# Re-pipelining the layer-0 loop: post-processing of earlier row pairs, the adjacency turn and the later layer norm are moved to new places on all compute engines

A Trainium2 kernel in raw Bass, reviewed for correctness before it was run.

## The reference

~~~python
import numpy as np
import jax
import jax.numpy as jnp
def _softmax(x, axis=-1):
    return jax.nn.softmax(x, axis=axis)
def _gelu(x):
    return jax.nn.gelu(x, approximate=True)
def _silu(x):
    return jax.nn.silu(x)
def _sigmoid(x):
    return jax.nn.sigmoid(x)
def _layernorm(x, axis=-1, eps=1e-05):
    m = jnp.mean(x, axis=axis, keepdims=True)
    v = jnp.var(x, axis=axis, keepdims=True)
    return (x - m) / jnp.sqrt(v + eps)
def _scatter_add(tgt, idx, src, axis=0):
    return tgt.at[idx].add(src)
def _segment_sum(src, seg, n):
    return jax.ops.segment_sum(src, seg, n)
kernel_name = 'mk_adj_preln_d2_adj_r2_2b9f6e'
def setup_inputs(seed: int=0):
    np.random.seed(seed)
    _w = jnp.asarray
    def _rec_inputs():
        import jax
        import jax.numpy as jnp
        _gk = jax.random.key(seed)
        x = -0.0005963 + 1.001 * jax.random.normal(jax.random.fold_in(_gk, 1), (3327, 256), jnp.float32)
        _a = jax.random.bernoulli(jax.random.fold_in(_gk, 2), 0.00480914, (3327, 3327))
        _a = jnp.logical_or(_a, jnp.swapaxes(_a, -1, -2))
        _a = jnp.logical_or(_a, jnp.eye(3327, dtype=bool))
        _af = _a.astype(jnp.float32)
        adj = _af
        return (x, adj)
    x, adj = _rec_inputs()
    def _L0_gnn_setup():
        import jax, jax.numpy as jnp
        import numpy as np
        N = 3072
        D_IN = 256
        D_OUT = 256
        DENSITY = 0.005
        key = jax.random.key(seed)
        ks = jax.random.split(key, 12)
        x = jax.random.normal(ks[0], (N, D_IN), dtype=jnp.float32)
        adj_a = (jax.random.uniform(ks[1], (N, N)) < DENSITY).astype(jnp.float32)
        adj_b = (jax.random.uniform(ks[2], (N, N)) < DENSITY).astype(jnp.float32)
        W_sa = jax.random.normal(ks[3], (D_IN, D_OUT), dtype=jnp.float32) * (1.414 / np.sqrt(D_IN + D_OUT))
        a_sa = jax.random.normal(ks[4], (1, 2 * D_OUT), dtype=jnp.float32) * (1.414 / np.sqrt(1 + 2 * D_OUT))
        stdv = 1.0 / np.sqrt(D_OUT)
        W_gcnb = jax.random.uniform(ks[5], (D_IN, D_OUT), minval=-stdv, maxval=stdv, dtype=jnp.float32)
        b_gcnb = jax.random.uniform(ks[6], (D_OUT,), minval=-stdv, maxval=stdv, dtype=jnp.float32)
        s = 1.0 / np.sqrt(2 * D_IN)
        Wa = jax.random.uniform(ks[7], (1, 2 * D_IN), minval=-s, maxval=s, dtype=jnp.float32)
        ba = jax.random.uniform(ks[8], (1,), minval=-s, maxval=s, dtype=jnp.float32)
        Wb = jax.random.uniform(ks[9], (1, 2 * D_IN), minval=-s, maxval=s, dtype=jnp.float32)
        bb = jax.random.uniform(ks[10], (1,), minval=-s, maxval=s, dtype=jnp.float32)
        return {'x': x, 'adj_a': adj_a, 'adj_b': adj_b, 'W_sa': W_sa, 'a_sa': a_sa, 'W_gcnb': W_gcnb, 'b_gcnb': b_gcnb, 'Wa': Wa, 'ba': ba, 'Wb': Wb, 'bb': bb}
    _L0_gnn_all = _L0_gnn_setup()
    _L0_gnn_in = {k: v for k, v in _L0_gnn_all.items() if k in ('W_sa', 'a_sa', 'W_gcnb', 'b_gcnb', 'Wa', 'ba', 'Wb', 'bb')}
    del _L0_gnn_all
    def _L1_gnn_setup():
        import jax, jax.numpy as jnp
        import numpy as np
        N = 8192
        D_IN = 256
        D_OUT = 256
        AVG_DEG = 32.0
        key = jax.random.key(seed)
        k1, k2, k3, k4 = jax.random.split(key, 4)
        p = AVG_DEG / N
        adjacency = (jax.random.uniform(k1, (N, N)) < p).astype(jnp.float32)
        adjacency = jnp.maximum(adjacency, adjacency.T)
        node_degree = jnp.sum(adjacency, axis=1, keepdims=True) + 1.0
        x = jax.random.normal(k2, (N, D_IN), dtype=jnp.float32)
        W = jax.random.normal(k3, (D_IN, D_OUT), dtype=jnp.float32) * (1.0 / np.sqrt(D_IN))
        b = jax.random.normal(k4, (D_OUT,), dtype=jnp.float32) * 0.01
        return {'x': x, 'adjacency': adjacency, 'node_degree': node_degree, 'W': W, 'b': b}
    _L1_gnn_all = _L1_gnn_setup()
    _L1_gnn_in = {k: v for k, v in _L1_gnn_all.items() if k in ('W', 'b')}
    del _L1_gnn_all
    return {'x': x, 'adj': adj, 'L0_gnn_W_sa': _L0_gnn_in['W_sa'], 'L0_gnn_a_sa': _L0_gnn_in['a_sa'], 'L0_gnn_W_gcnb': _L0_gnn_in['W_gcnb'], 'L0_gnn_b_gcnb': _L0_gnn_in['b_gcnb'], 'L0_gnn_Wa': _L0_gnn_in['Wa'], 'L0_gnn_ba': _L0_gnn_in['ba'], 'L0_gnn_Wb': _L0_gnn_in['Wb'], 'L0_gnn_bb': _L0_gnn_in['bb'], 'L1_gnn_W': _L1_gnn_in['W'], 'L1_gnn_b': _L1_gnn_in['b']}
def reference(x, adj, L0_gnn_W_sa, L0_gnn_a_sa, L0_gnn_W_gcnb, L0_gnn_b_gcnb, L0_gnn_Wa, L0_gnn_ba, L0_gnn_Wb, L0_gnn_bb, L1_gnn_W, L1_gnn_b):
    import jax
    import jax.numpy as jnp
    def _L0_gnn_ref(x, adj_a, adj_b, W_sa, a_sa, W_gcnb, b_gcnb, Wa, ba, Wb, bb):
        import jax, jax.numpy as jnp
        import numpy as np
        N = 3072
        D_IN = 256
        D_OUT = 256
        DENSITY = 0.005
        type_sum_a = adj_a @ x
        type_sum_b = adj_b @ x
        attn_a = jax.nn.sigmoid(jnp.concatenate([type_sum_a, x], axis=1) @ Wa.T + ba)
        attn_b = jax.nn.sigmoid(jnp.concatenate([type_sum_b, x], axis=1) @ Wb.T + bb)
        h = x @ W_sa
        Hd = h.shape[1]
        s_left = h @ a_sa[0, :Hd]
        s_right = h @ a_sa[0, Hd:]
        scores = s_left[:, None] + s_right[None, :]
        e = jnp.where(adj_a != 0, jnp.exp(-jax.nn.leaky_relu(scores, 0.01)), 0.0)
        attn = e / (jnp.sum(e, axis=1, keepdims=True) + 1e-05)
        x_a = attn @ h
        x_b = adj_b @ (x @ W_gcnb) + b_gcnb
        return jax.nn.sigmoid(attn_a * x_a + attn_b * x_b)
    def _L1_gnn_ref(x, adjacency, node_degree, W, b):
        import jax, jax.numpy as jnp
        import numpy as np
        N = 8192
        D_IN = 256
        D_OUT = 256
        AVG_DEG = 32.0
        n = adjacency.shape[0]
        a_hat = adjacency + jnp.eye(n, dtype=adjacency.dtype)
        dinv = jax.lax.rsqrt(node_degree)
        a_norm = dinv * a_hat * dinv
        pooled = a_norm @ x + x
        return jax.nn.relu(pooled @ W + b)
    deg = jnp.maximum((adj != 0).astype(jnp.float32).sum(-1), 1.0)
    h = jnp.maximum(_layernorm(x, axis=-1), 0.0)
    x = x + _L0_gnn_ref(h, adj, adj, L0_gnn_W_sa, L0_gnn_a_sa, L0_gnn_W_gcnb, L0_gnn_b_gcnb, L0_gnn_Wa, L0_gnn_ba, L0_gnn_Wb, L0_gnn_bb)
    h = jnp.maximum(_layernorm(x, axis=-1), 0.0)
    x = x + _L1_gnn_ref(h, adj, deg[..., None], L1_gnn_W, L1_gnn_b)
    return x
_drawn_inputs = setup_inputs
def setup_inputs(seed=0):
    import zlib
    import numpy as np
    out = dict(_drawn_inputs(seed))
    spreads = {}
    factors = {'L0_gnn_W_sa': 29.143,
     'L0_gnn_a_sa': 60.307,
     'L0_gnn_b_gcnb': 52.572,
     'L0_gnn_Wa': 4.933,
     'L1_gnn_b': 8.0}
    for name, (base, spread) in spreads.items():
        noise = np.random.default_rng([zlib.crc32(name.encode()), seed]).standard_normal(out[name].shape)
        drawn = base * np.exp(spread * noise) if base else spread * noise
        out[name] = jnp.asarray(drawn.astype(out[name].dtype))
    for name, factor in factors.items():
        out[name] = (out[name] * factor).astype(out[name].dtype)
    return out
~~~

## The kernel before

This version passed the check below.

~~~python
from contextlib import ExitStack
import concourse.bass as bass
from concourse import mybir
F32 = mybir.dt.float32
F16 = mybir.dt.float16
BF16 = mybir.dt.bfloat16
U32 = mybir.dt.uint32
ALU = mybir.AluOpType
ACT = mybir.ActivationFunctionType
P = 128
QUAD = 32
LN_EPS = 1e-5
SUM_EPS = 1e-5
SLOPE = 0.01
def gnn_kernel(nc, x, adj, W_sa, a_sa, W_g, b_g, Wa, ba, Wb, bb, W1, b1, out):
    N, D = x.shape
    PAIRS = -(-N // (2 * P))
    TILES = 2 * PAIRS
    QN = TILES * QUAD
    HALVES = D // P
    HW = D + 2
    ones_col = D
    GROUPS = [(0, 4), (4, 8), (8, PAIRS)]
    AGROUPS = [(0, 4), (4, 8), (8, PAIRS)]
    with ExitStack() as ctx:
        def sb(name, shape, dt=F32):
            return ctx.enter_context(nc.sbuf_tensor(name, shape, dt))
        def ps(name):
            return ctx.enter_context(nc.psum_tensor(name, [P, 512], F32))
        def sem(name):
            return ctx.enter_context(nc.semaphore(name))
        adjT_store = nc.dram_tensor("adjT_store", [PAIRS, P, PAIRS * 256], U32, kind="Internal").ap()
        xs = sb("xs", [P, TILES, D])
        h1 = [sb(f"h1_{l}", [P, TILES, HW], F16) for l in range(2)]
        h2 = [sb(f"h2_{l}", [P, TILES, D], F16) for l in range(2)]
        stage = sb("stage", [P, 2, 4, QN], BF16)
        adjT = sb("adjT", [P, PAIRS, 2, P, 2], BF16)
        Z = sb("Z", [P, PAIRS, 2, 2 * P])
        E2 = sb("E2", [P, PAIRS, 2, 2 * P], BF16)
        sl = sb("sl", [P, TILES * P])
        slp = sb("slp", [P, 2 * P])
        srw = sb("srw", [P, TILES, 4])
        sr99 = sb("sr99", [P, TILES])
        vr = sb("vr", [P, TILES])
        el = sb("el", [P, TILES])
        mv = sb("mv", [P, 2, 2, 2])
        bst = sb("bst", [P, 2, 2, 6])
        ve = sb("ve", [P, 2, 2])
        rstd = sb("rstd", [P, 2, 2])
        nmr = sb("nmr", [P, 2, 2])
        mhalf = sb("mhalf", [P, 2])
        lneps = sb("lneps", [P, 2])
        hf = sb("hf", [P, 2, 2, D])
        hT = sb("hT", [P, 2, HALVES, 2 * P])
        ident = sb("ident", [P, P])
        wsa = sb("wsa", [P, HALVES, D])
        wg = sb("wg", [P, HALVES, HW])
        w1 = sb("w1", [P, HALVES, D])
        w4 = sb("w4", [P, HALVES, 4])
        wlrep = sb("wlrep", [P, HALVES, P])
        ones = sb("ones", [P, P])
        arep = sb("arep", [P, 2 * D])
        prod = sb("prod", [P, D])
        bias4 = sb("bias4", [P, 2, 4])
        bgrep = sb("bgrep", [P, D])
        b1rep = sb("b1rep", [P, D])
        Th = sb("Th", [P, 2, HW])
        AE = sb("AE", [P, 2, D])
        TTa = sb("TTa", [P, 2, HALVES, P])
        TTe = sb("TTe", [P, 2, HALVES, P])
        degm = sb("degm", [P, 2])
        dr = sb("dr", [P, TILES])
        drp = sb("drp", [P, 2])
        ssum = sb("ssum", [P, 2])
        rs = sb("rs", [P, 2])
        zg = sb("zg", [P, 2, 2])
        eg = sb("eg", [P, 2, 2])
        eg1 = sb("eg1", [P, 2, 2])
        gate = sb("gate", [P, 2, 2])
        ub = sb("ub", [P, 2, D])
        wm = sb("wm", [P, 2, D])
        wx = sb("wx", [P, 2, D])
        hp = sb("hp", [P, 2, D])
        osb = sb("osb", [P, 2, D])
        accE = [ps("accE0"), ps("accE1")]
        accA = [ps("accA0"), ps("accA1")]
        tp = ps("tp")
        dB = [ps("dB0"), ps("dB1")]
        dA = ps("dA")
        x_in = [sem(f"x_in{g}") for g in range(len(GROUPS))]
        w_in = sem("w_in")
        pads = sem("pads")
        consts = sem("consts")
        id0 = sem("id0")
        wprep = sem("wprep")
        wchain = sem("wchain")
        stats = [sem(f"stats_{l}") for l in range(2)]
        bnr = [sem(f"bnr_{l}") for l in range(2)]
        vplus = [sem(f"vplus_{l}") for l in range(2)]
        rstd_ok = [sem(f"rstd_ok_{l}") for l in range(2)]
        nmr_ok = [sem(f"nmr_ok_{l}") for l in range(2)]
        hf_ok = [sem(f"hf_ok_{l}") for l in range(2)]
        h1_ok = [sem(f"h1_ok_{l}") for l in range(2)]
        h2_ok = sem("h2_ok")
        hT_ps = sem("hT_ps")
        hT_ok = sem("hT_ok")
        proj = sem("proj")
        srw_ok = sem("srw_ok")
        sl_ok = sem("sl_ok")
        adj_in = sem("adj_in")
        tr_done = sem("tr_done")
        stored = sem("stored")
        a_done = sem("a_done")
        slp_ok = sem("slp_ok")
        vr_ok = sem("vr_ok")
        sr99_ok = sem("sr99_ok")
        pl_ok = sem("pl_ok")
        exp_ok = sem("exp_ok")
        mask_ok = sem("mask_ok")
        e2_ok = sem("e2_ok")
        unit_done = sem("unit_done")
        th_ok = sem("th_ok")
        deg_c = sem("deg_c")
        deg_ok = sem("deg_ok")
        tp_w = sem("tp_w")
        tp_ev = sem("tp_ev")
        db_ok = sem("db_ok")
        da_ok = sem("da_ok")
        rs_c = sem("rs_c")
        rs_ok = sem("rs_ok")
        ae_ok = sem("ae_ok")
        zg_ok = sem("zg_ok")
        eg_ok = sem("eg_ok")
        gate_c = sem("gate_c")
        gate_ok = sem("gate_ok")
        ub_ok = sem("ub_ok")
        wm_c = sem("wm_c")
        wm_ok = sem("wm_ok")
        wx_ok = sem("wx_ok")
        x1_c = sem("x1_c")
        x1_ok = sem("x1_ok")
        adj_ld = [sem(f"adj_ld{g}") for g in range(len(AGROUPS))]
        grp_done = [sem(f"grp_done{g}") for g in range(len(AGROUPS))]
        hp_ok = sem("hp_ok")
        pt_c = sem("pt_c")
        pool_ok = sem("pool_ok")
        drp_ok = sem("drp_ok")
        l1t_w = sem("l1t_w")
        l1t_ev = sem("l1t_ev")
        l1d_ok = sem("l1d_ok")
        ob_c = sem("ob_c")
        o_ok = sem("o_ok")
        o_out = sem("o_out")
        N_WDMA = 14
        block = ctx.enter_context(nc.Block())
        @block.sync
        def _(sp):
            sp.wait_ge(pads, 2)
            for g, (u0, u1) in enumerate(GROUPS):
                for b in range(4):
                    full = u1 if (b < 3 or u1 < PAIRS) else PAIRS - 1
                    src = bass.AP(x.tensor, (QN * b + 64 * u0) * D,
                                  [[2 * D, QUAD], [64 * D, full - u0], [1, 2 * D]])
                    dst = xs[32 * b:32 * b + 32, 2 * u0:2 * full, :].rearrange("p (u v) d -> p u (v d)", v=2)
                    sp.dma_start(dst, src).then_inc(x_in[g], 16)
                    if full < u1:
                        r0 = QN * b + 64 * full
                        src = bass.AP(x.tensor, r0 * D, [[2 * D, QUAD - 1], [1, 2 * D]])
                        dst = xs[96:96 + QUAD - 1, 2 * full:2 * u1, :].rearrange("p v d -> p (v d)")
                        sp.dma_start(dst, src).then_inc(x_in[g], 16)
                        src = bass.AP(x.tensor, (N - 1) * D, [[D, 1], [1, D]])
                        sp.dma_start(xs[P - 1:P, 2 * full, :], src).then_inc(x_in[g], 16)
            with sp.Fori(0, PAIRS) as q:
                sp.wait_ge(tr_done, q + 1)
                sp.dma_start(adjT_store[bass.ds(q, 1)].rearrange("a p n -> p (a n)"),
                             adjT[:].rearrange("p u e i v -> p (u e i v)").bitcast(U32)).then_inc(stored, 16)
            sp.wait_ge(stored, 16 * PAIRS)
            def load_pair(q):
                for g, (u0, u1) in enumerate(AGROUPS):
                    yield g, (adjT[:, u0:u1].rearrange("p u e i v -> p (u e i v)").bitcast(U32),
                              adjT_store[bass.ds(q, 1), :, 256 * u0:256 * u1].rearrange("a p n -> p (a n)"))
            sp.wait_ge(mask_ok, PAIRS * PAIRS)
            sp.wait_ge(a_done, TILES)
            for g, (dst, src) in load_pair(0):
                sp.dma_start(dst, src).then_inc(adj_ld[g], 16)
            with sp.Fori(0, PAIRS - 1) as q:
                for g, (dst, src) in load_pair(q + 1):
                    sp.wait_ge(grp_done[g], q + 1)
                    sp.dma_start(dst, src).then_inc(adj_ld[g], 16)
        @block.gpsimd
        def _(pool):
            pool.memset(ident[:], 0.0).then_inc(id0, 1)
            pool.memset(ones[:], 1.0).then_inc(consts, 1)
            pool.memset(mhalf[:], -0.5).then_inc(consts, 1)
            pool.memset(lneps[:], LN_EPS).then_inc(consts, 1)
            for l in range(2):
                pool.memset(h1[l][:, :, ones_col:HW], 1.0).then_inc(consts, 1)
            pool.wait_ge(id0, 1)
            pool.affine_select(out=ident[:], in_=ident[:], compare_op=ALU.not_equal, fill=1.0, base=0,
                               pattern=[[-1, P]], channel_multiplier=1).then_inc(consts, 1)
            def load_adj(q, last=False):
                n = 0
                for b in range(4):
                    w = QN if b < 3 else QN - 1
                    for e in range(2):
                        short = last and e == 1
                        base = q * (64 * N) + (e * N + QN * b)
                        dst = stage[32 * b:32 * b + 32, e]
                        src = bass.AP(adj.tensor, base, [[2 * N, QUAD], [QN * N, 3 if short else 4], [1, w]])
                        pool.dma_start(dst[:, 0:3 if short else 4, 0:w], src).then_inc(adj_in, 16)
                        n += 1
                        if short:
                            src = bass.AP(adj.tensor, base + 3 * QN * N, [[2 * N, QUAD - 1], [1, w]])
                            pool.dma_start(dst[0:QUAD - 1, 3, 0:w], src).then_inc(adj_in, 16)
                            n += 1
                return n
            def inv_std(i, par, l):
                pool.wait_ge(stats[l], i + 1)
                pool.tensor_tensor(ve[:, par], mv[:, par, :, 1], lneps[:], ALU.add).then_inc(vplus[l], 1)
                pool.wait_ge(vplus[l], i + 1)
                if l:
                    pool.wait_ge(h2_ok, PAIRS + i)
                elif i >= 2:
                    pool.wait_ge(hf_ok[0], 2 * (i - 1))
                pool.tensor_tensor(rstd[:, par], ve[:, par], mhalf[:], ALU.pow).then_inc(rstd_ok[l], 1)
            def first_part(i, par, l, dst):
                pool.wait_ge(hf_ok[l], 2 * i + 2)
                pool.tensor_copy(dst, hf[:, par]).then_inc(h1_ok[l], 1)
            def later_h(q):
                inv_std(q, 0, 1)
                first_part(q, 0, 1, h1[1][:, bass.ds(2 * q, 2), 0:D])
            pool.wait_ge(pads, 1)
            load_adj(0)
            pool.wait_ge(consts, 6)
            for i in range(PAIRS + 2):
                if i < PAIRS:
                    inv_std(i, i % 2, 0)
                if i >= 2:
                    first_part(i - 2, i % 2, 0, h1[0][:, 2 * (i - 2):2 * (i - 1), 0:D])
            pool.wait_ge(tr_done, 1)
            load_adj(1)
            with pool.Fori(0, PAIRS - 3) as q:
                pool.wait_ge(tr_done, q + 2)
                load_adj(q + 2)
                later_h(q)
            pool.wait_ge(tr_done, PAIRS - 1)
            pool.memset(stage[:, 1, 3, :], 0.0).then_inc(pads, 1)
            pool.wait_ge(pads, 3)
            load_adj(PAIRS - 1, last=True)
            later_h(PAIRS - 3)
            later_h(PAIRS - 2)
            later_h(PAIRS - 1)
            def self_h(q):
                pool.tensor_tensor(hp[:], h1[1][:, bass.ds(2 * q, 2), 0:D], h2[1][:, bass.ds(2 * q, 2), :],
                                   ALU.add).then_inc(hp_ok, 1)
            pool.wait_ge(h2_ok, 2 * PAIRS)
            self_h(0)
            with pool.Fori(0, PAIRS - 1) as q:
                pool.wait_ge(pool_ok, 2 * q + 2)
                self_h(q + 1)
        @block.scalar
        def _(act):
            def wdma(dst, src, scattered=False):
                act.dma_start(dst, src, allow_slow_non_contiguous=scattered).then_inc(w_in, 16)
            rep = lambda t, off, n: bass.AP(t.tensor, off, [[0, P], [1, n]])
            wdma(wsa[:], W_sa.rearrange("(h p) o -> p h o", p=P))
            wdma(arep[:], rep(a_sa, 0, 2 * D))
            for k, w in enumerate((Wa, Wb)):
                wdma(w4[:, :, 1 + k], w[0, D:2 * D].rearrange("(h p) -> p h", p=P), True)
                wdma(wg[:, :, D + k], w[0, 0:D].rearrange("(h p) -> p h", p=P), True)
            wdma(wg[:, :, 0:D], W_g.rearrange("(h p) o -> p h o", p=P))
            wdma(bgrep[:], rep(b_g, 0, D))
            for e in range(2):
                wdma(bias4[:, e, 1:2], rep(ba, 0, 1))
                wdma(bias4[:, e, 2:3], rep(bb, 0, 1))
            wdma(w1[:], W1.rearrange("(h p) o -> p h o", p=P))
            wdma(b1rep[:], rep(b1, 0, D))
            def norm(i, par, l, src):
                if l:
                    act.wait_ge(hT_ps, PAIRS)
                act.wait_ge(nmr_ok[l], i + 1)
                for e in range(2):
                    act.activation(hf[:, par, e], src[:, e], ACT.Relu, bias=nmr[:, par, e:e + 1],
                                   scale=rstd[:, par, e:e + 1]).then_inc(hf_ok[l], 1)
            for i in range(PAIRS + 2):
                if i < PAIRS:
                    act.wait_ge(x_in[[g for g, (a, b) in enumerate(GROUPS) if a <= i < b][0]],
                                16 * (4 if i < GROUPS[-1][0] else 6))
                    if i >= 2:
                        act.wait_ge(h2_ok, i - 1)
                        act.wait_ge(hT_ps, i - 1)
                    norm(i, i % 2, 0, xs[:, 2 * i:2 * i + 2])
                j = i - 1
                if 0 <= j < PAIRS:
                    act.wait_ge(hT_ps, j + 1)
                    if j >= 2:
                        act.wait_ge(proj, 2 * (j - 1))
                    act.activation(hT[:, j % 2], [tp, dA][j % 2][:].rearrange("p (h n) -> p h n", h=HALVES),
                                   ACT.Copy).then_inc(hT_ok, 1)
                j = i - 2
                if 0 <= j < PAIRS:
                    act.wait_ge(proj, 2 * j + 2)
                    act.activation(sl[:, 2 * P * j:2 * P * (j + 1)], dB[j % 2][:, 0:2 * P],
                                   ACT.Copy).then_inc(sl_ok, 1)
            act.wait_ge(sl_ok, PAIRS)
            act.wait_ge(srw_ok, PAIRS)
            act.activation(vr[:], srw[:, :, 0], ACT.Exp, scale=-SLOPE).then_inc(vr_ok, 1)
            act.activation(el[:], srw[:, :, 3], ACT.Exp, scale=SLOPE).then_inc(vr_ok, 1)
            act.wait_ge(sr99_ok, 1)
            def leaky(m, u, fresh):
                if not fresh:
                    act.wait_ge(unit_done, (m - 1) * PAIRS + (u + 1))
                for v in range(2):
                    t = 2 * u + v
                    ins = act.activation(Z[:, u, v], slp[:], ACT.Relu, bias=sr99[:, t:t + 1], scale=1.0 - SLOPE)
                ins.then_inc(pl_ok, 1)
            def expo(m, u):
                act.wait_ge(pl_ok, m * PAIRS + (u + 1))
                act.activation(Z[:, u], Z[:, u], ACT.Exp, scale=-1.0).then_inc(exp_ok, 1)
            def sums_out(m):
                for e in range(2):
                    act.wait_ge(a_done, 2 * m + (e + 1))
                    if e == 0:
                        act.wait_ge(deg_ok, m)
                        act.wait_ge(tp_w, 2 * m)
                    act.activation(Th[:, e, 0:D + 1], accA[e][:, 0:D + 1], ACT.Copy).then_inc(th_ok, 1)
            def turned_a(m):
                act.wait_ge(tp_w, 2 * m + 1)
                act.wait_ge(db_ok, m)
                act.activation(TTa[:].rearrange("p e h i -> p (e h i)"), tp[:], ACT.Copy).then_inc(tp_ev, 1)
            def attn_out(q):
                act.wait_ge(rs_ok, q + 1)
                for e in range(2):
                    act.activation(AE[:, e], accE[e][:, 0:D], ACT.Copy, scale=rs[:, e:e + 1]).then_inc(ae_ok, 1)
            def turned_e(q):
                act.wait_ge(tp_w, 2 * q + 2)
                act.activation(TTe[:].rearrange("p e h i -> p (e h i)"), tp[:], ACT.Copy).then_inc(tp_ev, 1)
            def gate_exp(q):
                act.wait_ge(zg_ok, q + 1)
                act.activation(eg[:], zg[:], ACT.Exp, scale=-1.0).then_inc(eg_ok, 1)
            def gated_b(q):
                act.wait_ge(gate_ok, q + 1)
                act.wait_ge(db_ok, q + 1)
                for e in range(2):
                    act.activation(ub[:, e], dB[e][:, 0:D], ACT.Copy, scale=gate[:, e, 1:2]).then_inc(ub_ok, 1)
            def half_tanh(q):
                act.wait_ge(wm_ok, 2 * q + 2)
                act.activation(wx[:], wm[:], ACT.Tanh, scale=0.5).then_inc(wx_ok, 1)
            def norm_later(q):
                act.wait_ge(x1_ok, q + 1)
                act.wait_ge(h2_ok, PAIRS + q)
                norm(q, 0, 1, xs[:, bass.ds(2 * q, 2)])
            def layer0(m, q):
                act.activation(slp[:], sl[:, bass.ds(m * (2 * P), 2 * P)], ACT.Copy).then_inc(slp_ok, 1)
                act.wait_ge(slp_ok, m + 1)
                for u in range(PAIRS + 1):
                    if u < PAIRS:
                        leaky(m, u, q is None)
                    if u >= 1:
                        expo(m, u - 1)
                    if q is not None:
                        if u == 3:
                            gate_exp(q)
                            attn_out(q)
                        if u == 5:
                            gated_b(q)
                        if u == 7:
                            turned_e(q)
                        if u == 10:
                            half_tanh(q)
                        if u == 13:
                            norm_later(q)
                    if u == 9:
                        sums_out(m)
                    if u == 12:
                        turned_a(m)
            layer0(0, None)
            with act.Fori(0, PAIRS - 1) as q:
                layer0(q + 1, q)
            last = PAIRS - 1
            attn_out(last)
            gate_exp(last)
            turned_e(last)
            gated_b(last)
            half_tanh(last)
            norm_later(last)
            def turned_p(q):
                act.wait_ge(l1t_w, q + 1)
                act.activation(TTa[:].rearrange("p e h i -> p (e h i)"), tp[:], ACT.Copy).then_inc(l1t_ev, 1)
            def store_out(q, rows=QUAD):
                for b in range(4):
                    k = rows if b == 3 else QUAD
                    dst = bass.AP(out.tensor, (QN * b) * D + q * (64 * D), [[2 * D, k], [1, 2 * D]])
                    act.dma_start(dst, osb[32 * b:32 * b + k].rearrange("p e d -> p (e d)")).then_inc(o_out, 16)
            turned_p(0)
            with act.Fori(0, PAIRS - 1) as q:
                act.wait_ge(o_ok, q + 1)
                store_out(q)
                turned_p(q + 1)
            act.wait_ge(o_ok, PAIRS)
            store_out(PAIRS - 1, QUAD - 1)
            dst = bass.AP(out.tensor, (N - 1) * D, [[D, 1], [1, D]])
            act.dma_start(dst, osb[P - 1:P, 0, :]).then_inc(o_out, 16)
            act.wait_ge(o_out, 64 * PAIRS + 16)
        @block.tensor
        def _(pe):
            def transposes(dst, src):
                for e in range(2):
                    for h in range(HALVES):
                        ins = pe.transpose(dst[:, (e * HALVES + h) * P:(e * HALVES + h + 1) * P],
                                           src[:, e, h * P:(h + 1) * P], ident[:])
                return ins
            def adj_tile(u, v, e, l, first, last):
                w = adjT[:, u, e, :, v]
                t = 2 * u + v
                pe.matmul(accA[e][:, 0:D + 1], w, h1[l][:, t, 0:D + 1], start=first, stop=False)
                return pe.matmul(accA[e][:, 0:D], w, h2[l][:, t, :], start=False, stop=last)
            pe.wait_ge(consts, 6)
            for i in range(PAIRS + 3):
                if i < PAIRS:
                    pe.wait_ge(hf_ok[0], 2 * i + 2)
                    if i >= 2:
                        pe.wait_ge(hT_ok, i - 1)
                    dst = [tp, dA][i % 2]
                    for h in range(HALVES):
                        for e in range(2):
                            ins = pe.transpose(dst[:, (2 * h + e) * P:(2 * h + e + 1) * P],
                                               hf[:, i % 2, e, h * P:(h + 1) * P], ident[:])
                    ins.then_inc(hT_ps, 1)
                j = i - 1
                if 0 <= j < PAIRS:
                    if j == 0:
                        pe.wait_ge(wprep, 1)
                    pe.wait_ge(hT_ok, j + 1)
                    if j >= 2:
                        pe.wait_ge(srw_ok, j - 1)
                        pe.wait_ge(sl_ok, j - 1)
                    for e in range(2):
                        for h in range(HALVES):
                            ins = pe.matmul(accE[j % 2][:, 4 * e:4 * e + 4], hT[:, j % 2, h, e * P:(e + 1) * P],
                                            w4[:, h, :], start=(h == 0), stop=(h == HALVES - 1))
                    ins.then_inc(proj, 1)
                    for h in range(HALVES):
                        ins = pe.matmul(dB[j % 2][:, 0:2 * P], wlrep[:, h, :], hT[:, j % 2, h, :],
                                        start=(h == 0), stop=(h == HALVES - 1))
                    ins.then_inc(proj, 1)
                j = i - 3
                if 0 <= j < PAIRS:
                    if j == 0:
                        pe.wait_ge(tr_done, 1)
                    pe.wait_ge(h1_ok[0], j + 1)
                    pe.wait_ge(h2_ok, j + 1)
                    for v in range(2):
                        for e in range(2):
                            last = j == PAIRS - 1 and v == 1
                            ins = adj_tile(j, v, e, 0, j == 0 and v == 0, last)
                            if last:
                                ins.then_inc(a_done, 1)
            def adj_part(m, e):
                if e == 0:
                    pe.wait_ge(tr_done, m + 1)
                pe.wait_ge(th_ok, 2 * m + (e - 1))
                for u in range(PAIRS):
                    for v in range(2):
                        t = 2 * u + v
                        ins = adj_tile(u, v, e, 0, t == 0, t == TILES - 1)
                ins.then_inc(a_done, 1)
            def unit(m, u):
                pe.wait_ge(e2_ok, m * PAIRS + (u + 1))
                for v in range(2):
                    t = 2 * u + v
                    for e in range(2):
                        zhi = Z[:, u, v, e * P:(e + 1) * P].bitcast(BF16).rearrange("p (i w) -> p i w", w=2)[:, :, 1]
                        zlo = E2[:, u, v, e * P:(e + 1) * P]
                        pe.matmul(accE[e][:, 0:D + 1], zhi, h1[0][:, t, 0:D + 1], start=(t == 0), stop=False)
                        pe.matmul(accE[e][:, 0:D], zhi, h2[0][:, t, :], start=False, stop=False)
                        ins = pe.matmul(accE[e][:, 0:D + 1], zlo, h1[0][:, t, 0:D + 1], start=False,
                                        stop=(t == TILES - 1))
                ins.then_inc(unit_done, 1)
            def turn_a(m):
                pe.wait_ge(th_ok, 2 * m + 2)
                pe.wait_ge(tp_ev, 2 * m)
                transposes(tp, Th).then_inc(tp_w, 1)
            def dense_b(m):
                pe.wait_ge(tp_ev, 2 * m + 1)
                pe.wait_ge(ub_ok, 2 * m)
                for e in range(2):
                    for h in range(HALVES):
                        ins = pe.matmul(dB[e][:, 0:HW], TTa[:, e, h, :], wg[:, h, :], start=(h == 0),
                                        stop=(h == HALVES - 1))
                ins.then_inc(db_ok, 1)
            def turn_e(q):
                pe.wait_ge(ae_ok, 2 * q + 2)
                pe.wait_ge(tp_ev, 2 * q + 1)
                transposes(tp, AE).then_inc(tp_w, 1)
            def dense_a(q):
                pe.wait_ge(tp_ev, 2 * q + 2)
                pe.wait_ge(h2_ok, PAIRS + q)
                for e in range(2):
                    for h in range(HALVES):
                        ins = pe.matmul(dA[:, e * D:(e + 1) * D], TTe[:, e, h, :], wsa[:, h, :],
                                        start=(h == 0), stop=(h == HALVES - 1))
                ins.then_inc(da_ok, 1)
            def layer0(m, q):
                if q is not None:
                    adj_part(m, 0)
                    turn_e(q)
                    adj_part(m, 1)
                    dense_a(q)
                for u in range(PAIRS):
                    unit(m, u)
                    if u == 9:
                        turn_a(m)
                dense_b(m)
            pe.wait_ge(w_in, 16 * N_WDMA)
            pe.wait_ge(srw_ok, PAIRS)
            pe.wait_ge(sl_ok, PAIRS)
            layer0(0, None)
            with pe.Fori(0, PAIRS - 1) as q:
                layer0(q + 1, q)
            turn_e(PAIRS - 1)
            dense_a(PAIRS - 1)
            def group(m, g):
                pe.wait_ge(adj_ld[g], 16 * m + 16)
                u0, u1 = AGROUPS[g]
                pe.wait_ge(h2_ok, PAIRS + u1)
                pe.wait_ge(h1_ok[1], u1)
                for u in range(u0, u1):
                    for v in range(2):
                        for e in range(2):
                            t = 2 * u + v
                            ins = adj_tile(u, v, e, 1, t == 0, t == TILES - 1)
                ins.then_inc(grp_done[g], 1)
            def turn_p(q):
                pe.wait_ge(pool_ok, 2 * q + 2)
                transposes(tp, AE).then_inc(l1t_w, 1)
            def dense_p(q):
                pe.wait_ge(l1t_ev, q + 1)
                for e in range(2):
                    for h in range(HALVES):
                        ins = pe.matmul(dA[:, e * D:(e + 1) * D], TTa[:, e, h, :], w1[:, h, :],
                                        start=(h == 0), stop=(h == HALVES - 1))
                ins.then_inc(l1d_ok, 1)
            pe.wait_ge(th_ok, TILES)
            for g in range(3):
                group(0, g)
            def layer1(q, first=False):
                pe.wait_ge(pool_ok, 2 * q + 2)
                group(q + 1, 0)
                turn_p(q)
                group(q + 1, 1)
                group(q + 1, 2)
                if not first:
                    pe.wait_ge(o_ok, q)
                dense_p(q)
            layer1(0, True)
            with pe.Fori(1, PAIRS - 1) as q:
                layer1(q)
            turn_p(PAIRS - 1)
            pe.wait_ge(o_ok, PAIRS - 1)
            dense_p(PAIRS - 1)
        @block.vector
        def _(dve):
            dve.memset(stage[96:P, :, :, QN - 1:QN], 0.0).then_inc(pads, 1)
            dve.memset(xs[96:P, TILES - 1, :], 0.0).then_inc(pads, 1)
            dve.memset(bias4[:, :, 0:1], 0.0)
            dve.memset(bias4[:, :, 3:4], 0.0).then_inc(wchain, 1)
            def pair_stats(i, par, l, src):
                if l:
                    dve.wait_ge(nmr_ok[0], PAIRS)
                    dve.wait_ge(x1_ok, i + 1)
                for e in range(2):
                    ins = dve.bn_stats(bst[:, par, e], src[:, e])
                ins.then_inc(bnr[l], 1)
                if l:
                    dve.wait_ge(nmr_ok[0], PAIRS)
                dve.wait_ge(bnr[l], i + 1)
                for e in range(2):
                    ins = dve.bn_aggr(mv[:, par, e], bst[:, par, e])
                ins.then_inc(stats[l], 1)
            def pair_nmr(i, par, l):
                dve.wait_ge(rstd_ok[l], i + 1)
                dve.scalar_tensor_tensor(out=nmr[:, par], in0=mv[:, par, :, 0], scalar=-1.0, in1=rstd[:, par],
                                         op0=ALU.mult, op1=ALU.mult).then_inc(nmr_ok[l], 1)
            def second_part(i, par, l, first, dst):
                dve.wait_ge(h1_ok[l], i + 1)
                dve.tensor_tensor(dst, hf[:, par], first, ALU.subtract).then_inc(h2_ok, 1)
            def turn_adj():
                for e in range(2):
                    src = stage[:, e].bitcast(U32).rearrange("p b (u r) -> p b u r", r=QUAD)
                    dst = adjT[:, :, e].rearrange("p u (b c) v -> p b u (c v)", b=4).bitcast(U32)
                    ins = dve.transpose(dst, src)
                ins.then_inc(tr_done, 1)
            def weights():
                dve.wait_ge(w_in, 16 * N_WDMA)
                n = 1
                for h in range(HALVES):
                    for k, dst in enumerate((w4[:, h, 3:4], w4[:, h, 0:1])):
                        dve.tensor_tensor_reduce(out=prod[:], in0=wsa[:, h, :], in1=arep[:, k * D:(k + 1) * D],
                                                 scale=1.0, scalar=0.0, op0=ALU.mult, op1=ALU.add,
                                                 accum_out=dst).then_inc(wchain, 1)
                        n += 1
                        dve.wait_ge(wchain, n)
                dve.wait_ge(consts, 6)
                for h in range(HALVES):
                    ins = dve.tensor_scalar(wlrep[:, h, :], ones[:], w4[:, h, 3:4], None, ALU.mult)
                ins.then_inc(wprep, 1)
            for i in range(PAIRS + 4):
                if i < PAIRS:
                    g = [g for g, (a, b) in enumerate(GROUPS) if a <= i < b][0]
                    dve.wait_ge(x_in[g], 16 * (4 if g < len(GROUPS) - 1 else 6))
                    if i >= 2:
                        dve.wait_ge(nmr_ok[0], i - 1)
                    pair_stats(i, i % 2, 0, xs[:, 2 * i:2 * i + 2])
                if i == 0:
                    weights()
                j = i - 1
                if 0 <= j < PAIRS:
                    if j >= 2:
                        dve.wait_ge(hf_ok[0], 2 * (j - 1))
                    pair_nmr(j, j % 2, 0)
                j = i - 2
                if 0 <= j < PAIRS:
                    second_part(j, j % 2, 0, h1[0][:, 2 * j:2 * j + 2, 0:D], h2[0][:, 2 * j:2 * j + 2])
                if i == 2:
                    dve.wait_ge(adj_in, 16 * 8)
                    turn_adj()
                j = i - 4
                if 0 <= j < PAIRS:
                    dve.wait_ge(proj, 2 * j + 1)
                    dve.tensor_tensor(srw[:, 2 * j:2 * j + 2, :],
                                      accE[j % 2][:, 0:8].rearrange("p (e k) -> p e k", k=4), bias4[:],
                                      ALU.add).then_inc(srw_ok, 1)
            dve.wait_ge(srw_ok, PAIRS)
            dve.tensor_scalar(sr99[:], srw[:, :, 0], 1.0 - SLOPE, None, ALU.mult).then_inc(sr99_ok, 1)
            dve.wait_ge(vr_ok, 2)
            def mask(m, u):
                dve.wait_ge(exp_ok, m * PAIRS + (u + 1))
                for v in range(2):
                    t = 2 * u + v
                    ins = dve.scalar_tensor_tensor(out=Z[:, u, v], in0=adjT[:, u, :, :, v].rearrange("p e i -> p (e i)"),
                                                   scalar=vr[:, t:t + 1], in1=Z[:, u, v], op0=ALU.mult, op1=ALU.mult)
                ins.then_inc(mask_ok, 1)
            def split(m, u):
                dve.wait_ge(mask_ok, m * PAIRS + (u + 1))
                hi = Z[:, u].bitcast(BF16).rearrange("p v (i w) -> p v i w", w=2)[:, :, :, 1]
                dve.tensor_tensor(E2[:, u], Z[:, u], hi, ALU.subtract).then_inc(e2_ok, 1)
            def degrees(m):
                dve.wait_ge(th_ok, 2 * m + 2)
                dve.tensor_scalar(degm[:], Th[:, :, ones_col], 1.0, None, ALU.max).then_inc(deg_c, 1)
                dve.wait_ge(deg_c, m + 1)
                dve.reciprocal(dr[:, bass.ds(2 * m, 2)], degm[:]).then_inc(deg_ok, 1)
            def row_sums(q):
                dve.wait_ge(unit_done, q * PAIRS + PAIRS)
                for e in range(2):
                    ins = dve.scalar_tensor_tensor(out=ssum[:, e:e + 1], in0=el[:, bass.ds(2 * q + e, 1)],
                                                   scalar=SUM_EPS, in1=accE[e][:, ones_col:ones_col + 1],
                                                   op0=ALU.mult, op1=ALU.add)
                ins.then_inc(rs_c, 1)
                dve.wait_ge(rs_c, q + 1)
                dve.reciprocal(rs[:], ssum[:]).then_inc(rs_ok, 1)
            def gate_args(q):
                dve.wait_ge(db_ok, q + 1)
                for e in range(2):
                    ins = dve.tensor_tensor(zg[:, e:e + 1], dB[e][:, D:HW].rearrange("p (a k) -> p a k", a=1),
                                            srw[:, bass.ds(2 * q + e, 1), 1:3], ALU.add)
                ins.then_inc(zg_ok, 1)
            def gates(q):
                dve.wait_ge(eg_ok, q + 1)
                dve.tensor_scalar(eg1[:], eg[:], 1.0, None, ALU.add).then_inc(gate_c, 1)
                dve.wait_ge(gate_c, q + 1)
                dve.reciprocal(gate[:], eg1[:]).then_inc(gate_ok, 1)
            def mix(q):
                dve.wait_ge(ub_ok, 2 * q + 2)
                dve.wait_ge(da_ok, q + 1)
                for e in range(2):
                    dve.scalar_tensor_tensor(out=wm[:, e], in0=bgrep[:], scalar=gate[:, e, 1:2], in1=ub[:, e],
                                             op0=ALU.mult, op1=ALU.add).then_inc(wm_c, 1)
                for e in range(2):
                    dve.wait_ge(wm_c, 2 * q + (e + 1))
                    dve.scalar_tensor_tensor(out=wm[:, e], in0=dA[:, e * D:(e + 1) * D],
                                             scalar=gate[:, e, 0:1], in1=wm[:, e], op0=ALU.mult,
                                             op1=ALU.add).then_inc(wm_ok, 1)
            def residual(q):
                dve.wait_ge(h2_ok, PAIRS + q)
                dve.wait_ge(wx_ok, q + 1)
                dve.tensor_scalar(wm[:], wx[:], 0.5, 0.5, ALU.mult, ALU.add).then_inc(x1_c, 1)
                dve.wait_ge(x1_c, q + 1)
                dve.tensor_tensor(xs[:, bass.ds(2 * q, 2)], xs[:, bass.ds(2 * q, 2)], wm[:],
                                  ALU.add).then_inc(x1_ok, 1)
                pair_stats(q, 0, 1, xs[:, bass.ds(2 * q, 2)])
            def later_second(q):
                second_part(q, 0, 1, h1[1][:, bass.ds(2 * q, 2), 0:D], h2[1][:, bass.ds(2 * q, 2)])
            def layer0(m, q, adj_count):
                if q is not None:
                    dve.wait_ge(adj_in, adj_count)
                    dve.wait_ge(a_done, 2 * m)
                    dve.wait_ge(stored, 16 * m)
                    dve.wait_ge(mask_ok, m * PAIRS)
                    turn_adj()
                    row_sums(q)
                for u in range(PAIRS + 1):
                    if u < PAIRS:
                        mask(m, u)
                    if u >= 1:
                        split(m, u - 1)
                    if q is not None:
                        if u == 0:
                            gate_args(q)
                        if u == 3:
                            gates(q)
                        if u == 8:
                            mix(q)
                        if u == 11:
                            residual(q)
                        if u == 12:
                            pair_nmr(q, 0, 1)
                        if u == 13:
                            later_second(q)
                    if u == 11:
                        degrees(m)
            layer0(0, None, 0)
            with dve.Fori(0, PAIRS - 2) as q:
                layer0(q + 1, q, q * 128 + 256)
            layer0(PAIRS - 1, PAIRS - 2, 128 * PAIRS + 64)
            last = PAIRS - 1
            row_sums(last)
            gate_args(last)
            gates(last)
            mix(last)
            residual(last)
            pair_nmr(last, 0, 1)
            later_second(last)
            def pooled(m):
                dve.wait_ge(grp_done[-1], m + 1)
                dve.wait_ge(hp_ok, m + 1)
                dve.tensor_copy(drp[:], dr[:, bass.ds(2 * m, 2)]).then_inc(drp_ok, 1)
                for e in range(2):
                    dve.tensor_tensor(wm[:, e], accA[e][:, 0:D], hp[:, e], ALU.add).then_inc(pt_c, 1)
                dve.wait_ge(drp_ok, m + 1)
                for e in range(2):
                    dve.wait_ge(pt_c, 2 * m + (e + 1))
                    dve.scalar_tensor_tensor(out=AE[:, e], in0=wm[:, e], scalar=drp[:, e:e + 1], in1=hp[:, e],
                                             op0=ALU.mult, op1=ALU.add).then_inc(pool_ok, 1)
            def output(q, first=False):
                dve.wait_ge(l1d_ok, q + 1)
                dve.tensor_tensor(wx[:], dA[:].rearrange("p (e d) -> p e d", e=2),
                                  bass.AP(b1rep[:].tensor, 0, [[D, P], [0, 2], [1, D]]), ALU.add).then_inc(ob_c, 1)
                dve.wait_ge(ob_c, q + 1)
                if not first:
                    dve.wait_ge(o_out, 64 * q)
                dve.scalar_tensor_tensor(out=osb[:], in0=wx[:], scalar=0.0, in1=xs[:, bass.ds(2 * q, 2)],
                                         op0=ALU.max, op1=ALU.add).then_inc(o_ok, 1)
            pooled(0)
            dve.wait_ge(l1t_w, 1)
            pooled(1)
            output(0, True)
            with dve.Fori(1, PAIRS - 1) as q:
                dve.wait_ge(l1t_w, q + 1)
                pooled(q + 1)
                output(q)
            output(PAIRS - 1)
_INS = ['x', 'adj', 'L0_gnn_W_sa', 'L0_gnn_a_sa', 'L0_gnn_W_gcnb', 'L0_gnn_b_gcnb', 'L0_gnn_Wa', 'L0_gnn_ba',
        'L0_gnn_Wb', 'L0_gnn_bb', 'L1_gnn_W', 'L1_gnn_b']
def kernel(**inputs):
    import numpy as _np
    import concourse.bacc as _bacc
    from concourse import mybir as _mybir
    from concourse.bass_utils import run_bass_kernel_spmd as _run
    nc = _bacc.Bacc("TRN2", target_bir_lowering=False, num_devices=1)
    arrays, args = {}, []
    for name in _INS:
        a = _np.ascontiguousarray(inputs[name])
        arrays[f"in_{name}_dram"] = a
        args.append(nc.dram_tensor(f"in_{name}_dram", a.shape, _mybir.dt.from_np(a.dtype), kind="ExternalInput").ap())
    shape = inputs['x'].shape
    args.append(nc.dram_tensor("out_0_dram", shape, _mybir.dt.float32, kind="ExternalOutput").ap())
    gnn_kernel(nc, *args)
    r = _run(nc, [arrays], core_ids=[0])
    return r.results[0]["out_0_dram"]
~~~

## The change

The change re-times the layer-0 loop so that no engine waits long on another's post-processing. The next pair's adjacency is transposed at the end of a DVE trip, in `next_adj`. Row sums, gates, mix and residual of pair `q` move towards the end of trip `m = q + 1`, and the second layer norm of pair `p` slips one trip further, to `m = p + 2`. On PE, `turn_a` and `dense_b` run earlier among the units, and the last `turn_e`/`dense_a` is slotted between the first layer-1 groups. Pool and ACT loops are split to match.

~~~diff
--- before.py
+++ after.py
@@ -225,10 +225,9 @@
                 pool.tensor_tensor(rstd[:, par], ve[:, par], mhalf[:], ALU.pow).then_inc(rstd_ok[l], 1)
             def first_part(i, par, l, dst):
                 pool.wait_ge(hf_ok[l], 2 * i + 2)
                 pool.tensor_copy(dst, hf[:, par]).then_inc(h1_ok[l], 1)
-            def later_h(q):
-                inv_std(q, 0, 1)
+            def later_first(q):
                 first_part(q, 0, 1, h1[1][:, bass.ds(2 * q, 2), 0:D])
             pool.wait_ge(pads, 1)
             load_adj(0)
             pool.wait_ge(consts, 6)
@@ -238,19 +237,24 @@
                 if i >= 2:
                     first_part(i - 2, i % 2, 0, h1[0][:, 2 * (i - 2):2 * (i - 1), 0:D])
             pool.wait_ge(tr_done, 1)
             load_adj(1)
-            with pool.Fori(0, PAIRS - 3) as q:
-                pool.wait_ge(tr_done, q + 2)
-                load_adj(q + 2)
-                later_h(q)
+            pool.wait_ge(tr_done, 2)
+            load_adj(2)
+            with pool.Fori(0, PAIRS - 4) as q:
+                inv_std(q, 0, 1)
+                pool.wait_ge(tr_done, q + 3)
+                load_adj(q + 3)
+                later_first(q)
+            inv_std(PAIRS - 4, 0, 1)
             pool.wait_ge(tr_done, PAIRS - 1)
             pool.memset(stage[:, 1, 3, :], 0.0).then_inc(pads, 1)
             pool.wait_ge(pads, 3)
             load_adj(PAIRS - 1, last=True)
-            later_h(PAIRS - 3)
-            later_h(PAIRS - 2)
-            later_h(PAIRS - 1)
+            later_first(PAIRS - 4)
+            for q in range(PAIRS - 3, PAIRS):
+                inv_std(q, 0, 1)
+                later_first(q)
             def self_h(q):
                 pool.tensor_tensor(hp[:], h1[1][:, bass.ds(2 * q, 2), 0:D], h2[1][:, bass.ds(2 * q, 2), :],
                                    ALU.add).then_inc(hp_ok, 1)
             pool.wait_ge(h2_ok, 2 * PAIRS)
@@ -316,15 +320,14 @@
                 ins.then_inc(pl_ok, 1)
             def expo(m, u):
                 act.wait_ge(pl_ok, m * PAIRS + (u + 1))
                 act.activation(Z[:, u], Z[:, u], ACT.Exp, scale=-1.0).then_inc(exp_ok, 1)
-            def sums_out(m):
-                for e in range(2):
-                    act.wait_ge(a_done, 2 * m + (e + 1))
-                    if e == 0:
-                        act.wait_ge(deg_ok, m)
-                        act.wait_ge(tp_w, 2 * m)
-                    act.activation(Th[:, e, 0:D + 1], accA[e][:, 0:D + 1], ACT.Copy).then_inc(th_ok, 1)
+            def sums_out(m, e):
+                act.wait_ge(a_done, 2 * m + (e + 1))
+                if e == 0:
+                    act.wait_ge(deg_ok, m)
+                    act.wait_ge(tp_w, 2 * m)
+                act.activation(Th[:, e, 0:D + 1], accA[e][:, 0:D + 1], ACT.Copy).then_inc(th_ok, 1)
             def turned_a(m):
                 act.wait_ge(tp_w, 2 * m + 1)
                 act.wait_ge(db_ok, m)
                 act.activation(TTa[:].rearrange("p e h i -> p (e h i)"), tp[:], ACT.Copy).then_inc(tp_ev, 1)
@@ -349,40 +352,40 @@
             def norm_later(q):
                 act.wait_ge(x1_ok, q + 1)
                 act.wait_ge(h2_ok, PAIRS + q)
                 norm(q, 0, 1, xs[:, bass.ds(2 * q, 2)])
-            def layer0(m, q):
+            def layer0(m, q, p):
                 act.activation(slp[:], sl[:, bass.ds(m * (2 * P), 2 * P)], ACT.Copy).then_inc(slp_ok, 1)
                 act.wait_ge(slp_ok, m + 1)
                 for u in range(PAIRS + 1):
                     if u < PAIRS:
                         leaky(m, u, q is None)
                     if u >= 1:
                         expo(m, u - 1)
-                    if q is not None:
-                        if u == 3:
-                            gate_exp(q)
-                            attn_out(q)
-                        if u == 5:
-                            gated_b(q)
-                        if u == 7:
-                            turned_e(q)
-                        if u == 10:
-                            half_tanh(q)
-                        if u == 13:
-                            norm_later(q)
-                    if u == 9:
-                        sums_out(m)
-                    if u == 12:
-                        turned_a(m)
-            layer0(0, None)
-            with act.Fori(0, PAIRS - 1) as q:
-                layer0(q + 1, q)
+                    if p is not None and u == 3:
+                        norm_later(p)
+                    if q is not None and u == 11:
+                        attn_out(q)
+                        gate_exp(q)
+                if q is not None:
+                    gated_b(q)
+                sums_out(m, 0)
+                if q is not None:
+                    turned_e(q)
+                sums_out(m, 1)
+                if q is not None:
+                    half_tanh(q)
+                turned_a(m)
+            layer0(0, None, None)
+            layer0(1, 0, None)
+            with act.Fori(0, PAIRS - 2) as q:
+                layer0(q + 2, q + 1, q)
             last = PAIRS - 1
+            norm_later(last - 1)
             attn_out(last)
             gate_exp(last)
+            gated_b(last)
             turned_e(last)
-            gated_b(last)
             half_tanh(last)
             norm_later(last)
             def turned_p(q):
                 act.wait_ge(l1t_w, q + 1)
@@ -508,19 +511,18 @@
                     adj_part(m, 1)
                     dense_a(q)
                 for u in range(PAIRS):
                     unit(m, u)
-                    if u == 9:
+                    if u == 3:
                         turn_a(m)
-                dense_b(m)
+                    if u == 8:
+                        dense_b(m)
             pe.wait_ge(w_in, 16 * N_WDMA)
             pe.wait_ge(srw_ok, PAIRS)
             pe.wait_ge(sl_ok, PAIRS)
             layer0(0, None)
             with pe.Fori(0, PAIRS - 1) as q:
                 layer0(q + 1, q)
-            turn_e(PAIRS - 1)
-            dense_a(PAIRS - 1)
             def group(m, g):
                 pe.wait_ge(adj_ld[g], 16 * m + 16)
                 u0, u1 = AGROUPS[g]
                 pe.wait_ge(h2_ok, PAIRS + u1)
@@ -541,10 +543,13 @@
                         ins = pe.matmul(dA[:, e * D:(e + 1) * D], TTa[:, e, h, :], w1[:, h, :],
                                         start=(h == 0), stop=(h == HALVES - 1))
                 ins.then_inc(l1d_ok, 1)
             pe.wait_ge(th_ok, TILES)
-            for g in range(3):
-                group(0, g)
+            group(0, 0)
+            turn_e(PAIRS - 1)
+            group(0, 1)
+            dense_a(PAIRS - 1)
+            group(0, 2)
             def layer1(q, first=False):
                 pe.wait_ge(pool_ok, 2 * q + 2)
                 group(q + 1, 0)
                 turn_p(q)
@@ -690,43 +695,48 @@
                                   ALU.add).then_inc(x1_ok, 1)
                 pair_stats(q, 0, 1, xs[:, bass.ds(2 * q, 2)])
             def later_second(q):
                 second_part(q, 0, 1, h1[1][:, bass.ds(2 * q, 2), 0:D], h2[1][:, bass.ds(2 * q, 2)])
-            def layer0(m, q, adj_count):
-                if q is not None:
-                    dve.wait_ge(adj_in, adj_count)
-                    dve.wait_ge(a_done, 2 * m)
-                    dve.wait_ge(stored, 16 * m)
-                    dve.wait_ge(mask_ok, m * PAIRS)
-                    turn_adj()
-                    row_sums(q)
+            def next_adj(m, adj_count):
+                dve.wait_ge(adj_in, adj_count)
+                dve.wait_ge(a_done, 2 * m)
+                dve.wait_ge(stored, 16 * m)
+                dve.wait_ge(mask_ok, m * PAIRS)
+                turn_adj()
+            def layer0(m, q, p, adj_count):
                 for u in range(PAIRS + 1):
                     if u < PAIRS:
                         mask(m, u)
                     if u >= 1:
                         split(m, u - 1)
-                    if q is not None:
-                        if u == 0:
-                            gate_args(q)
-                        if u == 3:
-                            gates(q)
-                        if u == 8:
-                            mix(q)
-                        if u == 11:
-                            residual(q)
-                        if u == 12:
-                            pair_nmr(q, 0, 1)
-                        if u == 13:
-                            later_second(q)
-                    if u == 11:
-                        degrees(m)
-            layer0(0, None, 0)
-            with dve.Fori(0, PAIRS - 2) as q:
-                layer0(q + 1, q, q * 128 + 256)
-            layer0(PAIRS - 1, PAIRS - 2, 128 * PAIRS + 64)
+                    if p is not None:
+                        if u == 1:
+                            pair_nmr(p, 0, 1)
+                        if u == 9:
+                            later_second(p)
+                    if q is not None and u == 9:
+                        row_sums(q)
+                        gate_args(q)
+                    if q is not None and u == 11:
+                        gates(q)
+                if q is not None:
+                    mix(q)
+                degrees(m)
+                if adj_count is not None:
+                    next_adj(m + 1, adj_count)
+                if q is not None:
+                    residual(q)
+            layer0(0, None, None, 256)
+            layer0(1, 0, None, 128 * 3)
+            with dve.Fori(0, PAIRS - 4) as q:
+                layer0(q + 2, q + 1, q, q * 128 + 512)
             last = PAIRS - 1
+            layer0(last - 1, last - 2, last - 3, 128 * PAIRS + 64)
+            layer0(last, last - 1, last - 2, None)
+            pair_nmr(last - 1, 0, 1)
             row_sums(last)
             gate_args(last)
+            later_second(last - 1)
             gates(last)
             mix(last)
             residual(last)
             pair_nmr(last, 0, 1)
~~~

## The check

The check is the build for the chip, then a run in the instruction-level simulator with its race detector on. The run must end, and the outputs must be finite and agree with the reference within bounds. The ways it can end:

A. it passes
B. a data race: two accesses to the same memory (SBUF, PSUM or DRAM) that nothing orders, a PSUM bank conflict among them
C. a semaphore race: a wait that different increments can meet, or an increment or clear that is not ordered with a wait and can change what the wait sees
D. deadlock or hang: instructions wait on each other for ever, whether the build finds the cycle, the simulator stops, or the run times out
E. NaN or inf turns up in an output or on the way
F. wrong values: finite, but they differ from the reference by more than the check allows
G. a read of memory that was never written or still holds another tile's data, or an access out of bounds
H. the build refuses the kernel: no space, an operand or instruction that the hardware rules do not allow, or a check of the builder such as low-precision accumulation
I. the chip stops the program with an error

## The review, before the run

Sizes: N = 3327, so `PAIRS` = 13, `TILES` = 26, `QN` = 832.

**Counts**
- `adj_in`: a full `load_adj` is 8 DMAs (128) and the last is 12 (192). `next_adj(1)` waits for 256, `next_adj(2)` for 384, the loop for `q * 128 + 512`, and the last for 128·13 + 64 = 1728. All match. Each load is issued only after the previous turn's `tr_done`, so no foreign increment can satisfy a wait.
- Pool loads 0, 1 and 2, then 3..11 in nine trips, then 12. `inv_std` and `later_first` each run for 0..12.
- ACT runs m = 0, 1, 2..12. DVE runs 0, 1, 2..10, 11, 12. `norm_later`, `pair_nmr` and `later_second` each cover 0..12 once.
- `tp_w` and `tp_ev` keep the order turn_a(0), turn_e(0), turn_a(1), and so on, so 2m+1 and 2q+2 still hold.

**Deadlock**
- ACT `norm_later(p)` at u = 3 needs `pair_nmr(p)` at DVE u = 1. That needs `exp(m,1)`, issued at ACT u = 2. Safe.
- ACT `attn_out(q)` at u = 11 needs DVE u = 9, which needs `exp(m,9)` from ACT u = 10. Safe.
- PE `turn_a(m)` at u = 3 needs both `sums_out(m)`. From PE's work in trip m those need only `adj_part(m)` and `turn_e(q)`, which PE runs before the units.
- DVE `mix(q)` needs `dense_a(q)`, which needs `turned_e(q)`. ACT issues that before `half_tanh(q)`.
- Tail: `group(0, 2)` needs `h2_ok` 26, which needs `mix(12)` and so `dense_a(12)`. PE runs that first.

**PSUM**
- `accE` is restarted only after `turn_e(q)` has waited for `ae_ok`.
- `dB` is rewritten after `ub_ok` 2m, and `gate_args` precedes that through `zg_ok`, `eg_ok` and `gate_ok`.
- `dA` is guarded by `h2_ok`, `tp` by `tp_ev`, and `accA` by `th_ok`.
- `turn_e` and `dense_a` between the groups use banks other than `accA`, so they do not disturb its open accumulation.

**SBUF reuse**
- `wm`, `wx`, `ub`, `gate`, `rs`, `hf`, `rstd`, `mv`, `Th` and `TTa` were followed through their semaphores. Each overwrite has a chain from the last reader.
- `stage` is rewritten only after `tr_done`.

**`adjT` on DVE: the doubtful place**
- The overwrite side of `next_adj` is sound: `a_done`, `stored` and `mask_ok` cover PE, the store and the earlier masks.
- The read side is `mask(m, u)`, whose only wait is `dve.wait_ge(exp_ok, m * PAIRS + (u + 1))`. It never waits for `tr_done`.
- Before the change, `turn_adj()` was followed by `row_sums(q)`. Its `dve.wait_ge(rs_c, q + 1)` waits on a DVE instruction issued after the transposes, so they had finished before any mask.
- In the new code, for m ≥ 2, `residual` follows `next_adj`, and its `x1_c` wait does the same job.
- In `layer0(0, None, None, 256)`, `q` is None and no residual follows. The stream is the two transposes of `next_adj(1)`, then directly `mask(1, 0)`.
- `exp_ok` ≥ 14 comes from `expo(1, 0)`, behind `leaky(1, 0)`, which waits for `unit_done` ≥ 1 and `slp_ok` 2. None of these depends on `tr_done` 2. PE waits for that only in `adj_part(1, 0)`, after all units of trip 0.
- So `mask(1, 0)` reads `adjT[:, 0]`, which the transposes have just written, with program order only. `mask(1, 1)` is equally exposed, because the first self-wait is in `split(1, 0)`, issued after it.
- Each transpose moves 13·256 = 3328 words per partition. `exp_ok` 14 may well be met while they run.

The Trainium skill's VectorE page says the drain between Vector instructions does not make a same-engine read after write safe without a semaphore. The kernel respects this elsewhere: `bnr`, `deg_c`, `gate_c`, `wm_c`, `x1_c`, `slp_ok`, and even a `wchain` wait between writes of the scratch `prod`. A race detector that makes those waits necessary will report this pair.

Numerics, shapes, dtypes and bounds are unchanged. Static `bass.ds` slices were already used.

Least trust: the junction of DVE `layer0(0, None, None, 256)` with `layer0(1, 0, None, 128 * 3)`. The remaining doubt is whether the detector takes DVE program order as enough.

A 0.14, B 0.77, C 0.02, D 0.03, E 0.005, F 0.015, G 0.01, H 0.01, I 0.00
Forecast: B

## The result

The version failed with a data race.

~~~text
RaceCondition: Single-core race (core 0)
READ(adjT) without proper synchronization with prior op WRITE(adjT) which is DVE instruction #150, but this READ is only synchronized with DVE instructions through #148.
Prior Instruction I-2504 : DVE StreamTranspose wait:S[mask_ok]>=13 out=[dt.uint32@adjT_set:[[3328, 128], [32, 4], [256, 13], [1, 32]]] in=[dt.uint32@stage_set:[[3328, 128], [1, 1664]]] 
Current Instruction I-2507 : DVE TensorScalarPtr wait:S[exp_ok]>=14 out=[dt.float32@Z_set:[[6656, 128], [1, 256]]] in=[dt.bfloat16@adjT_set:[[6656, 128], [2, 256]], dt.float32@vr_set:[[26, 128], [1, 1]], dt.float32@Z_set:[[6656, 128], [1, 256]]] op0=AluOpType.mult reverse0=False op1=AluOpType.mult reverse1=False apply_transpose=False is_tensor_scalar_addr=False is_scalar_tensor_tensor=True is_tensor_tensor_scan=False negate_second_output=False 
~~~

## The repair

A later version passed the same check. Against the failing version:

~~~diff
--- before.py
+++ after.py
@@ -703,6 +703,7 @@
                 dve.wait_ge(mask_ok, m * PAIRS)
                 turn_adj()
             def layer0(m, q, p, adj_count):
+                dve.wait_ge(tr_done, m + 1)
                 for u in range(PAIRS + 1):
                     if u < PAIRS:
                         mask(m, u)
~~~

## Why

**The fault.** `turn_adj()` writes `adjT` with two DVE transposes, one per `e`, and `mask(m, u)` on the same engine reads it. The only wait in `mask` is `dve.wait_ge(exp_ok, m * PAIRS + (u + 1))`. The completion signal of the transposes, `ins.then_inc(tr_done, 1)`, was waited on by SP, PE and Pool, but nowhere by DVE.

Before the change this was covered by placement. Every in-loop `turn_adj()` was followed by `row_sums(q)`, whose `dve.wait_ge(rs_c, q + 1)` waits for a DVE instruction issued after the transposes. The first mask came after that wait.

The change moved the turn into `next_adj`, at the end of the previous trip. The only thing left after it is `if q is not None:` / `residual(q)`, whose `x1_c` wait can play the same part. In `layer0(0, None, None, 256)` `q` is None, so the residual is skipped. The stream runs from the two transposes of `next_adj(1)` straight to `mask(1, 0)`.

**Matching the message.**
- The prior write waits for `S[mask_ok]>=13`. That is `mask_ok, m * PAIRS` with m = 1, in `next_adj(1)`. It appears to be the `e` = 0 transpose, the first instruction after that wait.
- The read waits for `S[exp_ok]>=14`, which is 1·13 + (0 + 1), so it is `mask(1, 0)`. Its 256 elements at step 2 are the `p e i` view of `adjT[:, 0, :, :, v]`, so it touches what both transposes wrote.
- "Only synchronized with DVE instructions through #148" fits the `deg_c` self-wait before the turn. In `degrees(0)` the `tensor_scalar` is waited for through `deg_c`. The `reciprocal` comes next, then the transposes. With the write as #150, these count back to #149 and #148. The numbering is inferred.
- `exp_ok` brings nothing newer. `expo(1, 0)` stands behind `pl_ok`, `slp_ok` and `unit_done` ≥ 1, and none of these depends on `tr_done` 2. PE waits for that value only in `adj_part(1, 0)`.

**The repair.** It is one line at the head of DVE `layer0`: `dve.wait_ge(tr_done, m + 1)`. The prologue turn makes `tr_done` 1, and `next_adj(m + 1)` makes it m + 2. So trip m waits for exactly the turn that filled `adjT` for it. The increment sits on the second transpose, and the first precedes it in DVE's in-order queue.

The line cannot deadlock, because the increment comes from an instruction issued earlier in the same stream. It is a cure, since the reader now waits for its producer's completion.

Nothing else differs between the failing and the passing version. The rest of the re-pipelining, in Pool, ACT, PE and the DVE order, therefore passed as written.

**Not settled.** The run stopped at the first report. Whether the trips with m ≥ 2 were already ordered by `x1_c` follows from the code and from the older `rs_c` pattern having passed, but no run tests it alone. A wait only before `layer0(1, 0, None, 128 * 3)` might be enough; not run.

## On a chip

The skill's VectorE page says program order and the drain do not make a same-engine read after write safe, so the missing wait is a real gap on silicon by that rule. Harm from this pair is not shown: the page also says one intervening DVE op removes the stale read, and the second transpose lies between the reported write and the read. The second transpose is directly in front of the mask, but the stale data the page measured for a bulk write was in the writer's tail, and by the printed output pattern the `u` = 0 blocks are not last; a transpose as the writer is not among the page's measurements.

## The review in hindsight

The review named the exact junction, `layer0(0, None, None, 256)` followed by `layer0(1, 0, None, 128 * 3)`, and the pair the tool reported.

The deciding step was to treat the overwrite side and the read side of `adjT` separately. It accepted `a_done`, `stored` and `mask_ok` for the first. For the second it asked which wait on DVE carries the transposes' completion. Finding that the old cover was the incidental `rs_c` wait, it then checked each trip for a substitute and found none where `q` is None. Tracing what `exp_ok` ≥ 14 depends on closed the other way out.

One figure is wrong. "Each transpose moves 13·256 = 3328 words per partition" should be 3328 bf16 elements, or 1664 32-bit words, as `[1, 1664]` in the message shows. The forecast did not rest on it.

## What to carry to other kernels

When a producer is moved, list what stood between it and its reader on the same engine. A wait meant for other data may have been the only thing ordering them. Check peeled first and last trips on their own, since an `is not None` branch can remove the covering wait in just one of them. Where a completion semaphore already exists, let the reader wait on it directly, as `dve.wait_ge(tr_done, m + 1)` does here.
